# A change to a kernel

A Trainium2 kernel in Tile. Each change is traced through the code before it is run; then its result is given, and at the end why.

## The inputs

From the reference program:

~~~python
kernel_name = 'mk_adj_seq_d2_adj_512_4fa527'
~~~

The reference program's inputs, by name, type and shape:

~~~text
x: float32 [2708, 512]
adj: int32 [2708, 2708]
L0_gnn_Wq: float32 [512, 512]
L0_gnn_bq: float32 [512]
L0_gnn_Wk: float32 [512, 512]
L0_gnn_bk: float32 [512]
L0_gnn_Wv: float32 [512, 512]
L0_gnn_bv: float32 [512]
L0_gnn_Wo: float32 [512, 512]
L0_gnn_bo: float32 [512]
L0_gnn_W1: float32 [2048, 512]
L0_gnn_b1: float32 [2048]
L0_gnn_W2: float32 [512, 2048]
L0_gnn_b2: float32 [512]
L0_gnn_ln1_g: float32 [512]
L0_gnn_ln1_b: float32 [512]
L0_gnn_ln2_g: float32 [512]
L0_gnn_ln2_b: float32 [512]
L1_gnn_Wq: float32 [512, 512]
L1_gnn_bq: float32 [512]
L1_gnn_Wk: float32 [512, 512]
L1_gnn_bk: float32 [512]
L1_gnn_Wv: float32 [512, 512]
L1_gnn_bv: float32 [512]
L1_gnn_Wo: float32 [512, 512]
L1_gnn_bo: float32 [512]
L1_gnn_W1: float32 [2048, 512]
L1_gnn_b1: float32 [2048]
L1_gnn_W2: float32 [512, 2048]
L1_gnn_b2: float32 [512]
L1_gnn_ln1_g: float32 [512]
L1_gnn_ln1_b: float32 [512]
L1_gnn_ln2_g: float32 [512]
L1_gnn_ln2_b: float32 [512]
~~~

## The kernel

This version passes the check below. Parts that the changes do not touch are left out, as marked.

~~~python
from contextlib import ExitStack
import concourse.bass as bass
import concourse.tile as tile
from concourse import mybir
from concourse.masks import make_identity
from concourse._compat import with_exitstack
F32 = mybir.dt.float32
I32 = mybir.dt.int32
U16 = mybir.dt.uint16
BF16 = mybir.dt.bfloat16
AF = mybir.ActivationFunctionType
ALU = mybir.AluOpType
AX = mybir.AxisListType
PSUM = bass.MemoryType.PSUM
DRAM = bass.MemoryType.DRAM
P = 128
DM = 512
NH = 8
DK = DM // NH
FF = 2048
NC = DM // P
NP = NH // 2
NFC = FF // P
TB = 512
KB = 512
EPS = 1e-5
# ... lines 27 to 29 left out
LIST = 24
SEG = 247
# ... lines 32 to 35 left out
LAG = 3
# ... lines 37 to 39 left out
XB, XBS = 256, 11
# ... lines 41 to 58 left out
def by_rows(ctx: ExitStack, tc: tile.TileContext, x, xT, adj, layers, out):
    nc = tc.nc
    N = x.shape[0]
    NT = (N + P - 1) // P
    NKB = (N + KB - 1) // KB
    blocks = [(b, min(TB, N - b)) for b in range(0, N, TB)]
    const = ctx.enter_context(tc.tile_pool(name="const", bufs=1))
    big = ctx.enter_context(tc.tile_pool(name="big", bufs=1))
    dram = ctx.enter_context(tc.tile_pool(name="dram", bufs=1, space=DRAM))
    ident = const.tile([P, P], F32, name="ident")
    make_identity(nc, ident)
    mhalf = const.tile([P, 1], F32, name="mhalf")
# ... lines 71 to 77 left out
    def spread(pool, vec, name):
        t = pool.tile([P, DM], F32, name=name)
        nc.sync.dma_start(out=t, in_=vec.to_broadcast([P, DM]))
        return t
    def project(w, srcT):
        kT = big.tile([P, NP, N], F32, tag="kT", name="kT")
        v = big.tile([P, NT, DM], F32, tag="v", name="v")
        with tc.tile_pool(name="pw", bufs=1) as pw, tc.tile_pool(
            name="px", bufs=3
        ) as px, tc.tile_pool(name="pp", bufs=4, space=PSUM) as pp:
# ... lines 88 to 147 left out
    def attend(kT, v):
        with tc.tile_pool(name="aq", bufs=2) as aq, tc.tile_pool(
            name="am", bufs=2
        ) as am, tc.tile_pool(name="asc", bufs=4) as asc, tc.tile_pool(
            name="apt", bufs=6
        ) as apt, tc.tile_pool(name="asm", bufs=4) as asm, tc.tile_pool(
            name="ps_s", bufs=2, space=PSUM
        ) as ps_s, tc.tile_pool(name="ps_t", bufs=2, space=PSUM) as ps_t, tc.tile_pool(
# ... lines 156 to 202 left out
                nm = asm.tile([P, 2], F32, tag="nm", name="nm")
# ... lines 204 to 222 left out
                def flip(g):
                    pts = []
                    n = min(4, NT - g)
                    for a in range(2):
                        tp = ps_t.tile([P, 4, P], F32, tag="tp", name="tp")
                        for i in range(n):
                            nc.tensor.transpose(
                                tp[:, i, :r],
                                s[a][:r, (g + i) * P : (g + i + 1) * P],
                                ident[:r, :r],
                            )
                        pt = apt.tile([P, 4, P], F32, tag="pt", name="pt")
                        if a == 0:
                            nc.vector.tensor_copy(pt[:, :n, :r], tp[:, :n, :r])
                        else:
                            nc.scalar.copy(pt[:, :n, :r], tp[:, :n, :r])
                        pts.append(pt)
                    return g, n, pts
# ... lines 241 to 270 left out
            def finish(t, j, s, rb, ct):
                weigh(t, j, s, rb, ct)
                if j == NP - 1:
                    q0, r = t * P, min(P, N - t * P)
                    nc.sync.dma_start(out=chunked(cT_d)[:, :, q0 : q0 + r], in_=ct[:, :, :r])
# ... lines 276 to 287 left out
    def feed_forward(w, src, dst, dstT):
        w1 = big.tile([P, NC, FF], F32, tag="kT", name="w1")
        w2 = big.tile([P, NFC, DM], F32, tag="v", name="w2")
        with tc.tile_pool(name="fw", bufs=1) as fw, tc.tile_pool(
            name="fx", bufs=2
        ) as fx, tc.tile_pool(name="fh", bufs=NFC) as fh, tc.tile_pool(
            name="fs", bufs=4
        ) as fs, tc.tile_pool(name="ps_o", bufs=2, space=PSUM) as ps_o, tc.tile_pool(
            name="ps_t", bufs=2, space=PSUM
        ) as ps_t, tc.tile_pool(name="ps_f", bufs=3, space=PSUM) as ps_f:
# ... lines 298 to 326 left out
            e2 = spread(fw, w["ln2_b"], "e2")
            def norm(z, r, gain, shift):
                st = fs.tile([P, 6], F32, tag="st", name="st")
                nc.vector.bn_stats(st[:r], z[:r])
                mv = fs.tile([P, 2], F32, tag="mv", name="mv")
                nc.vector.bn_aggr(mv[:r], st[:r])
                va = fs.tile([P, 1], F32, tag="va", name="va")
                nc.vector.tensor_scalar(va[:r], mv[:r, 1:2], EPS, None, ALU.add)
                rd = fs.tile([P, 1], F32, tag="rd", name="rd")
                nc.gpsimd.tensor_tensor(rd[:r], va[:r], mhalf[:r], ALU.pow)
                nc.vector.tensor_scalar(
                    z[:r], z[:r], mv[:r, 0:1], rd[:r], ALU.subtract, ALU.mult
                )
                nc.vector.tensor_tensor(z[:r], z[:r], gain[:r], ALU.mult)
                nc.vector.tensor_tensor(z[:r], z[:r], shift[:r], ALU.add)
            def flip(z, r, to, t0):
                tp = ps_t.tile([P, NC, P], F32, tag="tp", name="tp")
                for c in range(NC):
                    nc.tensor.transpose(tp[:, c, :r], z[:r, c * P : (c + 1) * P], ident[:r, :r])
                nc.scalar.copy(to[:, :, t0 : t0 + r], tp[:, :, :r])
            def after_attention(i):
                b, bw = blocks[i]
                cg, xs = inputs.pop(i)
                hs = []
# ... lines 351 to 366 left out
            def turn(i, hs):
                b, bw = blocks[i]
                hT = fx.tile([P, NC, TB], F32, tag="hT", name="hT")
# ... lines 370 to 391 left out
            def finish(i, hs, fts):
                b, bw = blocks[i]
                oT = None
                if dstT is not None:
                    oT = fx.tile([P, NC, TB], F32, tag="cg", name="oT")
                for n, t0 in enumerate(range(0, bw, P)):
                    r = min(P, bw - t0)
                    ps = ps_o.tile([P, DM], F32, tag="po", name="po")
                    for f in range(NFC):
                        nc.tensor.matmul(
                            ps[:r],
                            fts[f][:, t0 : t0 + r],
                            w2[:, f, :],
                            start=(f == 0),
                            stop=(f == NFC - 1),
                        )
                    z = fs.tile([P, DM], F32, tag="z", name="z", bufs=3)
                    nc.vector.tensor_tensor(z[:r], ps[:r], hs[n][:r], ALU.add)
                    norm(z, r, g2, e2)
                    nc.sync.dma_start(out=dst[b + t0 : b + t0 + r, :], in_=z[:r])
                    if oT is not None:
                        flip(z, r, oT, t0)
                if oT is not None:
                    nc.sync.dma_start(out=chunked(dstT)[:, :, b : b + bw], in_=oT[:, :, :bw])
            hs = after_attention(0)
            hT = turn(0, hs)
            for i in range(len(blocks)):
                more = i + 1 < len(blocks)
# ... lines 420 to 423 left out
                if more:
                    hT = turn(i + 1, hs_next)
                finish(i, hs, fts)
                if more:
                    hs = hs_next
    for n, w in enumerate(layers):
        last = n == len(layers) - 1
# ... lines 431 to 434 left out
def by_edges(ctx: ExitStack, tc: tile.TileContext, x, xT, adj, layers, out, redo):
    nc = tc.nc
    N = x.shape[0]
    NT = (N + P - 1) // P
    LW = N - (NT - 1) * P
    NL = len(layers)
# ... lines 441 to 449 left out
    const = ctx.enter_context(tc.tile_pool(name="const", bufs=1))
    dram = ctx.enter_context(tc.tile_pool(name="dram", bufs=1, space=DRAM))
    wts = ctx.enter_context(tc.tile_pool(name="wts", bufs=1))
    rows = ctx.enter_context(tc.tile_pool(name="rows", bufs=1))
    small = ctx.enter_context(tc.tile_pool(name="small", bufs=4))
    dn = ctx.enter_context(tc.tile_pool(name="dn", bufs=2))
    ps_a = ctx.enter_context(tc.tile_pool(name="ps_a", bufs=1, space=PSUM))
    stage = ctx.enter_context(ExitStack())
    ps_f = ps = ps_s = None
    def places_of_psum(n, more=False):
# ... lines 460 to 462 left out
        ps = stage.enter_context(tc.tile_pool(name="ps", bufs=n, space=PSUM))
# ... lines 464 to 469 left out
    at = None
    ident = const.tile([P, P], F32, name="ident")
# ... lines 472 to 474 left out
    pr = ps.tile([P, DM], F32, tag="g", name="pr")
    for _ in range(WARM):
        nc.tensor.matmul(pr[:, :P], ones, ones, start=True, stop=True)
    mhalf = const.tile([P, 1], F32, name="mhalf")
# ... lines 479 to 483 left out
    ident_i = const.tile([P, NT], I32, name="ident_i")
# ... lines 485 to 490 left out
    xb_d = [None] + [dram.tile([N, DM], F32, name=f"xb_d{n}") for n in range(1, NL)]
# ... lines 492 to 495 left out
    def matrix(w, name, tag, by=None):
# ... lines 497 to 505 left out
    def row(w, name, tag=None):
# ... lines 507 to 509 left out
    def given_columns(w, by=nc.sync):
        cols = []
# ... lines 512 to 516 left out
    def lined(cols, by):
        pr = ps.tile([P, DM], F32, tag="g", name="pr")
        short = dn.tile([P, DM], F32, tag="row", name="short", bufs=3)
        for i, col in enumerate(cols):
# ... lines 521 to 529 left out
    def row_of(line, name, scale=None):
# ... lines 531 to 535 left out
    def project(xs, r, wm, name, other=False):
# ... lines 537 to 546 left out
    def rest(o, r):
        return [o[q * Q4 : q * Q4 + r] for q in range(1, 4)] if r <= Q4 else []
    def plus_rest(to, o, r, scale=None):
        for part in rest(o, r):
            if scale is None:
                nc.vector.tensor_tensor(to, part, to, ALU.add)
            else:
                nc.vector.scalar_tensor_tensor(to, part, scale, to, ALU.mult, ALU.add)
    def finish(steps):
        for _ in steps:
            pass
    def raw_columns(w, names, place):
        cols = []
        for i, name in enumerate(names):
# ... lines 561 to 567 stand in the diff
    def lists_of(pa):
        codes = [pa.tile([P, N], F32, tag=f"code{i}", name="code", bufs=1) for i in range(2)]
        def halves(code, kind, i):
# ... lines 571 to 580 left out
        nc.gpsimd.tensor_copy(diag, ident)
        parts = [(m, min(SEG, N - m)) for m in range(0, N, SEG)]
        eighth = pa.tile([P, NT, len(parts)], F32, tag="eighth", name="eighth", bufs=1)
# ... lines 584 to 607 left out
        by = pa.tile([P, LIST], F32, tag="by", name="by", bufs=1)
# ... lines 609 to 664 left out
        def counted():
# ... lines 666 to 683 left out
            b2, h2 = halved(before), halved(hot)
# ... lines 685 to 703 left out
            while step < LIST:
                nxt = pa.tile([P, LIST], F32, tag=f"run{k}", name=f"run{k}", bufs=1)
# ... lines 706 to 722 left out
        def ranked(hot, before, half):
            at = pa.tile([P, NT], F32, tag="at", name="at", bufs=1)
            for h in range(2):
                ts = slice(h * half, (h + 1) * half)
                pr = ps_a.tile([P, DM], F32, tag=f"a{h}", name="pr")
# ... lines 728 to 756 left out
            parts = []
            for h in range(2):
# ... lines 759 to 761 left out
                one = table[:, : half * P].rearrange("p (t c) -> p t c", c=P)
# ... lines 763 to 786 left out
        def inverted(parts):
            to = ps_a.tile([P, DM], F32, tag="a0", name="to")
# ... lines 789 to 807 left out
    def first(w, meanwhile):
        xg = []
        def load(by=nc.sync):
# ... lines 811 to 834 left out
        cols = given_columns(w, nc.scalar)
        wv = matrix(w, "Wv", "wv")
        pa = tc.tile_pool(name="pa", bufs=2)
        lists, counted, placing = lists_of(pa.__enter__())
        done, before = 0, None
# ... lines 840 to 878 left out
    def first_queries(bq, wq, parts, inverted, pa, tokens, last_keys, meanwhile):
# ... lines 880 to 896 left out
        for t in range(NT):
# ... lines 898 to 901 left out
            if t == 2:
# ... lines 903 to 905 left out
                at = ctx.enter_context(tc.tile_pool(name="at", bufs=2))
                for g in order[:3]:
                    own[g] = at.tile([P, DM], F32, tag="q", name="q", bufs=QB)
                to = dict(own)
# ... lines 910 to 940 left out
        xr = dn.tile([P, DM], F32, tag="row", name="xr", bufs=3)
        gather(xr[:r], x, ident_i[:r, g : g + 1])
        return xr
    def turned_own(g, xr):
        zT = dn.tile([P, NC, P], F32, tag="cT", name="zT", bufs=3)
# ... lines 946 to 952 left out
    def put(table, s, rows, group):
        move = nc.gpsimd.indirect_dma_start(
            out=table[:, :],
            out_offset=bass.IndirectOffsetOnAxis(ap=s, axis=0),
            in_=rows,
            in_offset=None,
            bounds_check=N - 1,
            oob_is_err=False,
        )
        tc.declare_no_dep(move.ins, group=group, reason="no two tokens have one place")
        tc.add_to_no_dep_group(group, move.ins)
        return move
# ... lines 965 to 982 left out
    def gather(to, table, s, most=N):
# ... lines 984 to 1005 left out
    class Tile:
        def __init__(self, g, q):
            self.g, self.r, self.q = g, size(g), q
            self.sc = at.tile([P, LIST, NH], F32, tag="sc", name="sc", bufs=2)
            self.p = at.tile([P, LIST, NH], F32, tag="p", name="p", bufs=2)
            self.acc = None
# ... lines 1012 to 1025 left out
        def weigh(self, kv, s0, c):
# ... lines 1027 to 1034 left out
            to = self.acc[:r] if s0 == 0 else kv[:r, :, DM:]
            for i in range(1, c):
                for h in range(NH):
                    hd = slice(h * DK, (h + 1) * DK)
                    nc.scalar.activation(
# ... lines 1040 to 1042 left out
                        scale=p[:r, s0 + i, h : h + 1],
# ... lines 1044 to 1054 left out
        def sums(self, peak):
# ... lines 1056 to 1069 left out
            su = small.tile([P, NH], F32, tag="su", name="su")
# ... lines 1071 to 1096 left out
    def loads(n):
        ready = []
        for g, s0, c in (chunk for g in order for chunk in chunks_of(g)):
            r = size(g)
            kv = rows_of_keys(n)
            for s in range(s0, s0 + c):
                load = gather(kv[:r, s - s0, :], kv_d[n], idx[:r, g, s : s + 1])
                for move in written[n]:
                    tc.add_manual_dep(
# ... lines 1106 to 1110 left out
                        reason="every row of keys is in its place",
                    )
                written[n].clear()
            ready.append(kv)
# ... lines 1115 to 1121 stand in the diff
        mv = small.tile([P, 2], F32, tag="mv", name="mv")
        nc.vector.bn_aggr(mv[:r], st[:r])
        va = small.tile([P, 1], F32, tag="va", name="va")
        nc.vector.tensor_scalar(va[:r], mv[:r, 1:2], EPS, None, ALU.add)
        rd = small.tile([P, 1], F32, tag="rd", name="rd")
        nc.gpsimd.tensor_tensor(rd[:r], va[:r], mhalf[:r], ALU.pow)
# ... lines 1128 to 1140 stand in the diff
            nc.tensor.transpose(tp[:, c, :r], z[:r, c * P : (c + 1) * P], ident[:r, :r])
        if shift is None:
            nc.scalar.copy(to, tp[:, :, :r])
            return
        for c in range(NC):
            nc.scalar.activation(
                to[:, c, :], tp[:, c, :r], AF.Identity, bias=shift[:, c : c + 1]
            )
    class Layer:
        def __init__(self, n, w):
            self.n, self.w, self.w1, self.w2, self.due = n, w, [], [], None
            self.apart, self.other = True, False
            self.stores = nc.sync
        def load_first(self):
            w = self.w
            self.wo = matrix(w, "Wo", "wo", nc.gpsimd if self.n == 0 else None)
            if self.n == 0:
                self.bo, place = row(w, "bo"), temp()
# ... lines 1159 to 1166 stand in the diff
            t = wts.tile([P, NC, 2 * P], F32, tag=f"w1_{j}", name="w1")
            by.dma_start(
                out=t, in_=chunked(self.w["W1"])[:, :, 2 * P * j : 2 * P * (j + 1)]
            )
            self.w1.append(t)
        def load_w2(self, j, by=nc.sync):
            t = wts.tile([P, 2, DM], F32, tag=f"w2_{j}", name="w2")
# ... lines 1174 to 1187 stand in the diff
            def sum_of(one, tag, other):
                t, u = row(w, one, tag), temp()
                nc.sync.dma_start(out=u, in_=other.to_broadcast([P, DM]))
                self.unsettled.append((t, u))
                return t
            if not part:
                self.e1b2 = sum_of("ln1_b", "e1b2", w["b2"])
                return
            self.g2 = row(w, "ln2_g")
            if self.n == NL - 1:
                self.e2 = row(w, "ln2_b", "e2")
            else:
                self.e2 = sum_of("ln2_b", "e2", layers[self.n + 1]["bo"])
        def load_next(self):
# ... lines 1202 to 1209 stand in the diff
                both = at.tile([P, SLOTS, DM], F32, tag="acc", name="zTs", bufs=2)
                places += [both[:, i] for i in range(SLOTS)]
            places += [at.tile([P, DM], F32, tag="cx", name="zTs", bufs=CXB) for _ in range(CXB)]
            places.append(temp())
            places = [place.rearrange("p (c t) -> p c t", c=NC) for place in places]
            for g, place in zip(tiles, places):
                nc.sync.dma_start(out=place, in_=zT_d[self.n][g])
            return list(zip(tiles, places))
        def two(self, tiles):
            both = dn.tile([P, 2, NC, P], F32, tag="hT", name="zTs", bufs=1)
# ... lines 1220 to 1222 left out
        def queries(self, tiles):
            zTs = []
            for i in range(len(tiles) + 1):
                while len(zTs) < min(i + 3, len(tiles)):
                    zT = dn.tile([P, NC, P], F32, tag="cT", name="zT", bufs=3)
# ... lines 1228 to 1234 left out
        def query(self, g, zT):
# ... lines 1236 to 1238 left out
            qs = dn.tile([P, DM], F32, tag="row", name="qs", bufs=3)
            nc.vector.scalar_tensor_tensor(
                qs[:r], q[:r], DK**-0.5, self.bq[:r], ALU.mult, ALU.add
            )
            plus_rest(qs[:r], q, r, DK**-0.5)
            self.kept()
            self.due = (g, qs)
        def kept(self):
            if self.due:
                g, qs = self.due
                r = size(g)
                self.stores.dma_start(out=q_d[self.n][g * P : g * P + r, :], in_=qs[:r])
            self.due = None
        def residuals(self, block):
            xbs = []
            for g in block:
                xb = dn.tile([P, DM], F32, tag="row", name="xb", bufs=3)
# ... lines 1256 to 1263 stand in the diff
                cT = dn.tile([P, NC, P], F32, tag="cT", name="cT", bufs=3)
                flip(cx, r, cT[:, :, :r], self.bv)
                cTs.append((g, r, cT))
            turn(block[0])
            xbs = xbs or self.residuals(block)
            yield
            if block == blocks[0]:
                turn(block[1])
                yield
            for i, xb in enumerate(xbs):
# ... lines 1274 to 1300 stand in the diff
                wide = [
                    at.tile([P, SLOTS, 2 * DM], F32, tag="kv", name="fts", bufs=KVB)
                    for _ in range(2)
                ]
                wide = [t.rearrange("p s (i w) -> p (s i) w", w=2 * P) for t in wide]
            def second(f, only=None, cols=slice(0, DM), to=None):
                c0 = 0
                for g, a in zip(block, accs):
                    a = a if to is None else to
                    r = size(g)
                    if only not in (None, g) or r <= Q4:
                        c0 += r
                        continue
                    nc.tensor.matmul(
                        a[:r, cols],
                        fts[f][:, c0 : c0 + r],
# ... lines 1317 to 1321 left out
            def quarters(f):
                c0 = 0
                for g, a in zip(block, accs):
# ... lines 1325 to 1334 left out
                    c0 += r
            for f in range(NFC):
                pf = ps_f.tile([P, DM], F32, tag="f", name="pf")
                for c in range(NC):
                    nc.tensor.matmul(
                        pf[:, :w],
                        self.w1[f // 2][:, c, f % 2 * P : f % 2 * P + P],
                        hT[:, c, :w],
# ... lines 1343 to 1345 left out
                if apart:
                    ft = wide[f // 8][:, f % 8, :]
                else:
# ... lines 1349 to 1354 stand in the diff
                    quarters(f)
                if apart and f % 4 == 0 and f:
                    quarters(f - 1)
                yield None
            if apart:
                for f in range(4):
                    second(f, block[1], slice(0, DM // 2))
                quarters(NFC - 1)
            for g in () if apart else block:
                for f in range(NFC - LAG, NFC):
                    second(f, g)
# ... lines 1366 to 1371 stand in the diff
                if apart and r > Q4:
                    st = small.tile([P, 2, 6], F32, tag="st2", name="st2", bufs=1)
                    for i in range(2):
                        cols = slice(i * DM // 2, (i + 1) * DM // 2)
                        if i:
                            a = ps_f.tile([P, DM], F32, tag="f", name="pf")
                        for f in range(0 if i else 4, NFC):
# ... lines 1379 to 1389 stand in the diff
        def prepared(self):
            place = wts.tile([P, NC, DM], F32, tag="wq", name="forms")
            place = place.rearrange("p c n -> p (c n)")
            W = 2 * P
            self.slots = [place[:, i * W : (i + 1) * W] for i in range(3)]
            sums = place[:, 3 * W : 6 * W].rearrange("p (two s t) -> p two s t", two=2, t=P)
            self.sums = [sums[:, i] for i in range(2)]
            self.other_slots = [place[:, i * W : (i + 1) * W] for i in range(3, 6)]
            self.more_fts = [place[:, i * W : (i + 1) * W] for i in (6, 7)]
# ... lines 1399 to 1417 left out
                j, i = n // 3 % (NFC // 2 - 1), (2, 0, 1)[n % 3]
                nc.sync.dma_start(out=self.slots[i], in_=form_d[j, i])
                self.asked += 1
# ... lines 1421 to 1427 stand in the diff
            def sums(j):
                f0, f1 = fts[2 * j], fts[2 * j + 1]
                s = self.sums[j % 2]
                nc.vector.tensor_tensor(s[:, 0], f1[:, P:], f0[:, P:], ALU.add)
                nc.vector.tensor_tensor(f0[:, P:], f0[:, :P], f0[:, P:], ALU.subtract)
# ... lines 1433 to 1438 stand in the diff
                for to, left, right, start, stop in (
                    (a1[:, L], f1[:, P:], t4, first, last),
                    (c0[:, R], s[:, 1], t2, first, False),
                    (c1[:, L], f0[:, P:], t3, first, False),
                    (c0[:, L], f0[:, :P], w[:, 0, L], False, last),
                    (a0[:, L], f1[:, :P], w[:, 1, L], first, False),
                    (c1[:, R], s[:, 0], w[:, 0, R], False, last),
                    (a0[:, R], s[:, 2], w[:, 1, R], False, last),
                ):
                    nc.tensor.matmul(to, left, right, start=start, stop=stop)
# ... lines 1449 to 1477 left out
            for cols in (L, R):
                for i in range(2):
                    f, w = 2 * J + i, self.w2[J]
                    nc.tensor.matmul(
                        a1[:, cols],
                        fts[f][:, P:],
                        w[:, i, cols],
# ... lines 1485 to 1488 left out
            zA, zB = hs
            u2 = dn.tile([P, W], F32, tag="ft", name="u2", bufs=4)
            u34 = dn.tile([P, DM], F32, tag="row", name="u34", bufs=3)
# ... lines 1492 to 1495 left out
            nc.scalar.copy(u2, c0[:, L])
            nc.vector.tensor_tensor(zA[:, L], u2, zA[:, L], ALU.add)
# ... lines 1498 to 1511 stand in the diff
            zTs = []
            def turn(i):
                g, z = block[i], zs[i]
                r = size(g)
# ... lines 1516 to 1522 stand in the diff
                turn(1)
            yield
            for i, (g, z) in enumerate(zip(block, zs)):
                r, zT = size(g), zTs[i]
                kv = kvs[:, i, :]
                k = project(lambda c: zT[:, c, :r], r, self.kv[0], "k")
                nc.vector.tensor_tensor(kv[:r, :DM], k[:r], self.bk[:r], ALU.add)
                plus_rest(kv[:r, :DM], k, r)
                if len(zTs) == 1:
                    turn(1)
                v = project(lambda c: zT[:, c, :r], r, self.kv[1], "v")
# ... lines 1534 to 1546 stand in the diff
    blocks += [(4, 13), (3, 14), (2, 15), (1, 16), (NT - 1, 0)]
    NB = len(blocks)
    order = [g for block in blocks for g in block]
    def attend(n, got):
        peak = small.tile([P, NT], F32, tag="peak", name="peak", bufs=1)
# ... lines 1552 to 1560 left out
        kv = next(loaded)
# ... lines 1562 to 1564 left out
        for k, step in enumerate(steps):
            if step:
                g, s0, c, i, last = step
# ... lines 1568 to 1595 left out
    def settled():
        held = small.tile([P, 1], F32, tag="held", name="held", bufs=1)
        nc.vector.tensor_reduce(held, flags, AX.X, ALU.min)
        yield
        pr = ps.tile([P, DM], F32, tag="g", name="pr")
# ... lines 1601 to 1618 left out
    got = {}
    ahead = attend(0, got)
    early = {}
# ... lines 1622 to 1626 left out
    def beside_queries(t):
# ... lines 1628 to 1635 left out
        if t > OWN + 1:
            advance(0.65)
        if t == NT - 10:
# ... lines 1639 to 1645 stand in the diff
            next(early[0])
            for _ in blocks[0]:
                next(early[0])
        if t == NT - 2:
            *_, early[0] = early[0]
            early[0] = early[0], now.turned(blocks[0], early[0])
    def temp():
        return dn.tile([P, DM], F32, tag="h", name="temp", bufs=4)
    first_queries(*first(layers[0], beside_keys), beside_queries)
    behind, pool = None, []
    for n in range(NL):
        last = n == NL - 1
        nxt = None if last else Layer(n + 1, layers[n + 1])
        if n > 0:
            streamed = now.queries(order[10:16])
            got = {}
            ahead = attend(n, got)
            for _ in range(2):
                now.query(*pool.pop(0))
            next(ahead)
            both = now.two(order[8:10])
            pool += [(g, both[:, i]) for i, g in enumerate(order[8:10])]
            next(streamed)
# ... lines 1669 to 1673 left out
            for i, _ in enumerate(streamed):
                if i == 1:
                    both = now.two(order[16:18])
                if i == 4:
                    now.stores = nc.sync
# ... lines 1679 to 1685 stand in the diff
            next(early[n])
            for _ in blocks[0]:
                next(early[n])
            streamed = now.queries(order[18 : 2 * AHEAD])
            next(streamed)
            now.query(order[17], both[:, 1])
            advance(0.6)
            next(streamed)
            advance(0.6)
            *_, hs = early[n]
            early[n] = hs, now.turned(blocks[0], hs)
            asking = now.queries(blocks[AHEAD])
            next(asking)
            finish(streamed)
# ... lines 1700 to 1706 stand in the diff
                asking = iter(())
            if n > 0 and 0 < k < NB - AHEAD:
                asking = now.queries(blocks[k + AHEAD])
# ... lines 1710 to 1714 left out
            if seven:
                working = now.feed_forward_by_seven(k, block, hs, hT)
            else:
                working = now.feed_forward(block, hs, hT)
# ... lines 1719 to 1737 stand in the diff
                    hT = now.turned(blocks[k + 1], hs_next)
                advance((PACE7 if seven else (PACE if k else PACES)[n])[f])
                if f in (0, 3, 7, 9) and (f or k):
                    next(asking, None)
# ... lines 1742 to 1748 left out
                if last and not more and f == 8:
                    checked()
                if last and not more and f == 10:
# ... lines 1752 to 1756 left out
                if not last:
# ... lines 1758 to 1761 left out
                    if (k, f) == (0, 13):
                        now.kv.append(matrix(nxt.w, "Wv", "wv", nc.scalar))
                    if (k, f) == (1, 0):
                        now.settle()
                        short = lined(now.cols, nc.sync)
                    if (k, f) == (NB - 1, 0):
                        places.clear()
                        now.wq = matrix(nxt.w, "Wq", "wq")
                    if (k, f) == (1, 2):
                        now.bk = row_of(short[0], "bk")
                        nxt.bq = row_of(short[1], "bq", DK**-0.5)
                if not last and not more:
                    if f % 2:
                        nxt.load_w1(f // 2)
                        if f > 2:
# ... lines 1777 to 1789 stand in the diff
        if not last:
            nxt.wq = now.wq
            for _ in range(2):
                nxt.query(*pool.pop(0))
                if len(pool) % 2:
                    next(behind)
            nxt.kept()
            for g in order[:2]:
                own[g] = asked(n + 1, g)
            finish(behind)
            behind = None
            now = nxt
    return again
def gnn_transformer(tc: tile.TileContext, x, xT, adj, layers, out):
    nc = tc.nc
    with tc.tile_pool(name="result", bufs=1) as result:
# ... lines 1806 to 1823 left out
        return nc.dram_tensor(name, a.shape, _mybir.dt.from_np(a.dtype), kind="ExternalInput").ap()
# ... lines 1825 to 1842 left out
~~~

## The check

Each version is built for the chip and then run in the instruction-level simulator with its race detector on. The run must end, and the outputs must be finite and agree with the reference within bounds. A version can fail by a data race, a semaphore race, a deadlock, NaN or inf, wrong values, a read of memory that it has not written, or a refusal by the build. The simulator fills memory that was never written with NaN and refuses most reads of bytes that still belong to an earlier tile. Tile gives a tile its slot at its first write; tiles of one tag take their slots in the order in which the code first writes them, while other ready work may be reordered; a deadlock over slots is found when the kernel is built.

## Change 1, to the kernel above

~~~diff
--- before.py
+++ after.py
@@ -561,7 +561,7 @@
             raw = place[:NC, i * P : (i + 1) * P]
             nc.sync.dma_start(out=raw, in_=w[name].rearrange("o (c p) -> (o c) p", p=P))
             t = small.tile([P, NC], F32, tag=name, name=name, bufs=1)
-            cols.append((t, raw, 1.0 if name == "bv" else -1.0))
+            cols.append((t, raw))
         return cols
     def size(g):
         return min(P, N - g * P)
@@ -1115,7 +1115,7 @@
             if len(ready) > EARLY:
                 yield ready.pop(0)
         yield from ready
-    def norm(z, r, gain, shift, st=None, between=None):
+    def norm(z, r, gain, shift=None, st=None):
         if st is None:
             st = small.tile([P, 6], F32, tag="st", name="st")
             nc.vector.bn_stats(st[:r], z[:r])
@@ -1128,13 +1128,49 @@
         nc.vector.scalar_tensor_tensor(
             z[:r], z[:r], mv[:r, 0:1], gain[:r], ALU.subtract, ALU.mult
         )
-        if between:
-            between()
+        if shift is None:
+            nc.vector.tensor_scalar(z[:r], z[:r], rd[:r], None, ALU.mult)
+            return
         nc.vector.scalar_tensor_tensor(z[:r], z[:r], rd[:r], shift[:r], ALU.mult, ALU.add)
-    def spread(z):
-        st = small.tile([P, 6], F32, tag="st", name="st")
-        nc.vector.bn_stats(st, z)
-        return st
+    class Norm:
+        def __init__(self, z, r, gain, junk):
+            self.z, self.r, self.gain, self.junk = z, r, gain, junk
+        def total(self, one, other):
+            r = self.r
+            su = small.tile([P, 1], F32, tag="zsum", name="zsum", bufs=2)
+            nc.vector.tensor_tensor_reduce(
+                out=self.z[:r],
+                in0=one,
+                in1=other,
+                scale=1.0,
+                scalar=0.0,
+                op0=ALU.add,
+                op1=ALU.add,
+                accum_out=su[:r],
+            )
+            self.nm = small.tile([P, 1], F32, tag="nm", name="nm", bufs=2)
+            nc.vector.tensor_scalar(self.nm[:r], su[:r], -1.0 / DM, None, ALU.mult)
+            return self
+        def squares(self):
+            r = self.r
+            self.sq = small.tile([P, 1], F32, tag="sq", name="sq", bufs=2)
+            nc.scalar.activation(
+                self.junk[:r], self.z[:r], AF.Square, bias=self.nm[:r], accum_out=self.sq[:r]
+            )
+        def centred(self):
+            r, z, nm = self.r, self.z, self.nm
+            va = small.tile([P, 1], F32, tag="va", name="va")
+            nc.gpsimd.tensor_scalar(va[:r], self.sq[:r], 1.0 / DM, EPS, ALU.mult, ALU.add)
+            self.rd = small.tile([P, 1], F32, tag="rd", name="rd")
+            nc.gpsimd.tensor_tensor(self.rd[:r], va[:r], mhalf[:r], ALU.pow)
+            nc.vector.scalar_tensor_tensor(
+                z[:r], z[:r], nm[:r], self.gain[:r], ALU.add, ALU.mult
+            )
+        def scaled(self):
+            r, z = self.r, self.z
+            nc.scalar.activation(z[:r], z[:r], AF.Copy, scale=self.rd[:r])
+    def added_row(z, r, row):
+        nc.gpsimd.dma_start(out=z[:r], in_=row[:r], accum_op=ALU.add)
     def flip(z, r, to, shift=None):
         tp = ps.tile([P, NC, P], F32, tag="g", name="tp")
         for c in range(NC):
@@ -1159,8 +1195,8 @@
             else:
                 place = dn.tile([P, DM], F32, tag="row", name="raw", bufs=3)
             self.g1 = row(w, "ln1_g")
-            self.unsettled = raw_columns(w, ("bv", "b2"), place)
-            self.bv, self.nb2 = [col[0] for col in self.unsettled]
+            self.unsettled = raw_columns(w, ("bv", "ln1_b"), place)
+            self.bv, self.e1 = [col[0] for col in self.unsettled]
             self.b1 = small.tile([P, NFC], F32, tag="b1", name="b1", bufs=2)
             nc.sync.dma_start(out=self.b1, in_=w["b1"])
         def load_w1(self, j, by=nc.sync):
@@ -1174,14 +1210,13 @@
             by.dma_start(out=t, in_=chunked(self.w["W2"])[:, 2 * j : 2 * j + 2, :])
             self.w2.append(t)
         def settle(self):
-            for t in self.unsettled:
-                if len(t) == 2:
-                    nc.vector.tensor_tensor(t[0], t[0], t[1], ALU.add)
+            for to, t in self.unsettled:
+                if t.shape[0] == P:
+                    nc.vector.tensor_tensor(to, to, t, ALU.add)
                     continue
-                to, raw, sign = t
                 pr = ps.tile([P, DM], F32, tag="g", name="pr")
-                nc.tensor.transpose(pr[:, :NC], raw, ident[:NC, :NC])
-                nc.vector.tensor_scalar(to, pr[:, :NC], sign, None, ALU.mult)
+                nc.tensor.transpose(pr[:, :NC], t, ident[:NC, :NC])
+                nc.vector.tensor_copy(to, pr[:, :NC])
             self.unsettled = []
         def load_second(self, part, temp):
             w = self.w
@@ -1202,8 +1237,8 @@
             nxt = layers[self.n + 1]
             self.cols = given_columns(nxt)
             place = dn.tile([P, DM], F32, tag="row", name="raw", bufs=3)
-            self.unsettled += raw_columns(nxt, ("bo",), place)
-            self.nbo = self.unsettled[-1][0]
+            self.unsettled += raw_columns(self.w, ("ln2_b",), place)
+            self.e2c = self.unsettled[-1][0]
         def preloaded(self, tiles, temp):
             places = []
             for _ in range(2):
@@ -1256,8 +1291,8 @@
                 fetch(self.n, xb, x if self.n == 0 else xb_d[self.n], g)
                 xbs.append(xb)
             return xbs
-        def attended(self, block, got, xbs=None):
-            cTs, hs = [], []
+        def attended(self, block, got, xbs=None, soon=False):
+            cTs, hs, norms = [], [], []
             def turn(g):
                 r = size(g)
                 cx = got.pop(g)
@@ -1274,27 +1309,40 @@
                 g, r, cT = cTs[i]
                 o = project(lambda c: cT[:, c, :r], r, self.wo, "o")
                 h = dn.tile([P, DM], F32, tag="h", name="h", bufs=4)
-                nc.vector.tensor_tensor(h[:r], o[:r], xb[:r], ALU.add)
-                plus_rest(h[:r], o, r)
-                if self.n == 0:
-                    nc.vector.tensor_tensor(h[:r], h[:r], self.bo[:r], ALU.add)
-                norm(h, r, self.g1, self.e1b2)
+                parts = [o[:r]] + rest(o, r)
+                last = xb[:r]
+                for part in parts if soon else parts[:-1]:
+                    nc.vector.tensor_tensor(h[:r], part, last, ALU.add)
+                    last = h[:r]
+                if soon:
+                    if self.n == 0 and block == blocks[0]:
+                        nc.vector.tensor_tensor(h[:r], h[:r], self.bo[:r], ALU.add)
+                    norm(h, r, self.g1)
+                else:
+                    norms.append(Norm(h, r, self.g1, xb).total(parts[-1], last))
                 hs.append(h)
                 if len(cTs) == 1:
                     turn(block[1])
+                for one in norms[-1:]:
+                    one.squares()
                 yield
+            for one in norms:
+                one.centred()
+            yield
+            for one in norms:
+                one.scaled()
             yield hs
         def turned(self, block, hs):
             hT = dn.tile([P, NC, 2 * P], F32, tag="hT", name="hT", bufs=1)
             c0 = 0
             for g, h in zip(block, hs):
                 r = size(g)
-                flip(h, r, hT[:, :, c0 : c0 + r], self.nb2)
+                flip(h, r, hT[:, :, c0 : c0 + r], self.e1)
                 c0 += r
             return hT
         def feed_forward(self, block, hs, hT):
             w = sum(size(g) for g in block)
-            accs = [ps_a.tile([P, DM], F32, tag=f"a{i}", name=f"a{i}") for i in range(len(block))]
+            accs = []
             fts = []
             apart = self.n == NL - 1 and block == blocks[-1]
             if apart:
@@ -1349,6 +1397,9 @@
                     ft = dn.tile([P, 2 * P], F32, tag="ft", name="ft", bufs=4)
                 nc.scalar.activation(ft[:, :w], pf[:, :w], AF.Relu, bias=self.b1[:, f : f + 1])
                 fts.append(ft)
+                if f == LAG:
+                    for i in range(len(block)):
+                        accs.append(ps_a.tile([P, DM], F32, tag=f"a{i}", name=f"a{i}"))
                 if f >= LAG and not apart:
                     second(f - LAG)
                 if not apart and f % 4 == 3 and f < NFC - 1:
@@ -1366,6 +1417,7 @@
                     if g == block[-1] and f == NFC - LAG:
                         quarters(NFC - 1)
             zs = []
+            soon = block == blocks[-1]
             for g, a, h in zip(block, accs, hs):
                 r = size(g)
                 z, st = h, None
@@ -1379,11 +1431,14 @@
                             second(f, g, cols, a)
                         nc.vector.tensor_tensor(z[:r, cols], a[:r, cols], h[:r, cols], ALU.add)
                         nc.vector.bn_stats(st[:r, i], z[:r, cols])
-                else:
+                elif soon:
                     nc.vector.tensor_tensor(z[:r], a[:r], h[:r], ALU.add)
                     plus_rest(z[:r], a, r)
-                norm(z, r, self.g2, self.e2, st)
-                if self.n == NL - 1:
+                else:
+                    zs.append(Norm(z, r, self.g2, a).total(a[:r], h[:r]))
+                    continue
+                norm(z, r, self.g2, self.e2 if apart else None, st)
+                if apart:
                     put(out, ident_i[:r, g : g + 1], z[:r], "out")
                 zs.append(z)
             yield zs
@@ -1421,7 +1476,7 @@
         def feed_forward_by_seven(self, k, block, hs, hT):
             J, W = NFC // 2 - 1, 2 * P
             L, R = slice(0, W), slice(W, DM)
-            a0, a1 = (ps_a.tile([P, DM], F32, tag=f"a{i}", name=f"a{i}") for i in range(2))
+            a0 = a1 = None
             c0, c1 = (ps_s.tile([P, DM], F32, tag=f"c{i}", name=f"c{i}") for i in range(2))
             fts = []
             base = 3 * J * (k - FORMED - 1)
@@ -1433,6 +1488,11 @@
                 nc.vector.tensor_tensor(s[:, 1], s[:, 0], f0[:, :P], ALU.subtract)
                 nc.vector.tensor_tensor(s[:, 2], f1[:, :P], s[:, 1], ALU.subtract)
             def products(j):
+                nonlocal a0, a1
+                if j == 0:
+                    a0, a1 = (
+                        ps_a.tile([P, DM], F32, tag=f"a{i}", name=f"a{i}") for i in range(2)
+                    )
                 f0, f1, w, s = fts[2 * j], fts[2 * j + 1], self.w2[j], self.sums[j % 2]
                 t2, t3, t4 = self.slots
                 first, last = j == 0, j == J - 1
@@ -1498,14 +1558,27 @@
             nc.vector.tensor_tensor(u2, c0[:, R], u2, ALU.add)
             nc.vector.tensor_tensor(pair(u34), pair(c1), twice(u2), ALU.add)
             nc.vector.tensor_tensor(zB[:, R], c1[:, R], zB[:, R], ALU.add)
-            nc.vector.tensor_tensor(zA, a0, zA, ALU.add)
-            nc.vector.tensor_tensor(zB, a1, zB, ALU.add)
             nc.vector.tensor_tensor(zA[:, R], u34[:, R], zA[:, R], ALU.add)
             nc.vector.tensor_tensor(pair(zB), pair(zB), twice(u34[:, L]), ALU.add)
-            stB = []
-            norm(zA, P, self.g2, self.e2, between=lambda: stB.append(spread(zB)))
-            norm(zB, P, self.g2, self.e2, stB[0])
-            yield list(hs)
+            yield [Norm(z, P, self.g2, a).total(a, z) for z, a in ((zA, a0), (zB, a1))]
+        def ended(self, block, norms):
+            for one in norms:
+                one.squares()
+                yield
+            for one in norms:
+                one.centred()
+            yield
+            for one in norms:
+                one.scaled()
+            yield
+            if self.n < NL - 1:
+                return
+            for one in norms:
+                added_row(one.z, one.r, self.e2)
+            yield
+            for g, one in zip(block, norms):
+                put(out, ident_i[: one.r, g : g + 1], one.z[: one.r], "out")
+            yield
         def keys_values(self, block, zs):
             n = self.n + 1
             kvs = at.tile([P, SLOTS, 2 * DM], F32, tag="kv", name="kvs", bufs=KVB)
@@ -1516,7 +1589,7 @@
                 zT = dn.tile([P, NC, P], F32, tag="cT", name="zT", bufs=3)
                 if r < P:
                     nc.gpsimd.memset(zT, 0.0)
-                flip(z, r, zT[:, :, :r], self.nbo)
+                flip(z, r, zT[:, :, :r], self.e2c)
                 zTs.append(zT)
             turn(0)
             if block != blocks[-1]:
@@ -1534,13 +1607,16 @@
                 nc.scalar.copy(kv[:r, DM:], v[:r])
                 plus_rest(kv[:r, DM:], v, r)
                 nc.sync.dma_start(out=zT_d[n][g], in_=zT)
-                nc.sync.dma_start(out=xb_d[n][g * P : g * P + r, :], in_=z[:r])
+                added_row(z, r, self.e2)
                 yield
             for i, g in enumerate(block):
                 r = size(g)
                 written[n].append(
                     put(kv_d[n], ident_i[:r, g : g + 1], kvs[:r, i, :], f"kv{n}")
                 )
+            for g, z in zip(block, zs):
+                r = size(g)
+                nc.sync.dma_start(out=xb_d[n][g * P : g * P + r, :], in_=z[:r])
             yield
     now = Layer(0, layers[0])
     blocks = [(20, 19), (18, 17), (8, 9), (7, 10), (6, 11), (5, 12)]
@@ -1639,7 +1715,7 @@
             early[0] = now.residuals(blocks[0])
         if t == NT - 8:
             until(blocks[0][0])
-            early[0] = now.attended(blocks[0], got, early[0])
+            early[0] = now.attended(blocks[0], got, early[0], True)
             next(early[0])
         if t == NT - 7:
             until(blocks[0][1])
@@ -1679,7 +1755,7 @@
                 if len(got) < 2 or i < 3:
                     advance(0.65)
             until(blocks[0][0])
-            early[n] = now.attended(blocks[0], got)
+            early[n] = now.attended(blocks[0], got, None, True)
             next(early[n])
             now.query(order[16], both[:, 0])
             until(blocks[0][1])
@@ -1700,7 +1776,7 @@
             now.apart = False
             now.load_w2(NFC // 2 - 1)
         hs, hT = early[n]
-        projecting = xbs = None
+        projecting = xbs = tail = None
         for k, block in enumerate(blocks):
             more = k + 1 < NB
             if k or n == 0:
@@ -1719,19 +1795,30 @@
             for f, zs in enumerate(working):
                 if f == NFC:
                     break
+                if f == 2:
+                    for g, h in zip(block, hs):
+                        added_row(h, size(g), now.e1b2)
+                if tail and f in (0, 1, 2, 3, 5, 8):
+                    next(tail, None)
                 if f in (5, 6, 7, 8) and behind:
                     next(behind)
                 if more and n == 0 and f == 5 + 2 * (k == 0):
                     xbs = now.residuals(blocks[k + 1])
-                if more and f == 10 + 2 * (k + n == 0):
+                if more and n == 0 and f == 8 + 2 * (k == 0):
+                    for g, xb in zip(blocks[k + 1], xbs):
+                        added_row(xb, size(g), now.bo)
+                soon = k + n == 0
+                if more and f == 10 + 2 * soon:
                     until(blocks[k + 1][0])
-                    projecting = now.attended(blocks[k + 1], got, xbs)
+                    projecting = now.attended(blocks[k + 1], got, xbs, soon)
                     xbs = None
                     next(projecting)
-                if more and f == 11 + 2 * (k + n == 0):
+                if more and f == 11 + 2 * soon:
                     until(blocks[k + 1][1])
                     next(projecting)
-                if more and f == 12 + 2 * (k + n == 0):
+                if more and (f == 12 or f == 13) and not soon:
+                    next(projecting)
+                if more and f == 14:
                     *_, hs_next = projecting
                 if more and f == NFC - 1:
                     finish(asking)
@@ -1777,13 +1864,15 @@
                             nxt.load_w2(f // 2 - 1)
                     if f == 6:
                         nxt.load_first()
+                    if f == 9:
                         nxt.load_second(0, temp)
                     if f == 13:
                         nxt.settle()
-                    if f == 7:
-                        finish(ahead)
+                    if f == 10:
                         pool += nxt.preloaded(order[:8], temp)
+            tail = now.ended(block, zs) if more else None
             if not last:
+                zs = [one.z for one in zs] if more else zs
                 behind = now.keys_values(block, zs)
             if more:
                 hs = hs_next
~~~

### Trace

1. Hunks in order.
   - raw_columns now gives pairs and drops the sign.
   - norm gets an optional shift and loses `between`; spread(z) is removed.
   - New class Norm: small tags zsum, nm, sq (bufs=2), va and rd. New added_row: an accumulating DMA on gpsimd.
   - load_first, settle and load_next now use columns ln1_b and ln2_b.
   - attended and turned take `soon`, Norm objects and e1.
   - feed_forward and feed_forward_by_seven ask for a0/a1 later and give Norm objects.
   - New generator ended. keys_values adds e2 by DMA and stores xb_d last.
   - Main loop: tail steps, bias adds, load_second(0) moved to f 9, preloaded moved to f 10, `finish(ahead)` removed.

2. Does the first residual keep its value? Before, h carried `ln1_b + b2` and the flip subtracted b2. Now h comes out of the norm bare, `flip(h, r, ..., self.e1)` adds ln1_b to the turned copy, and `if f == 2: ... added_row(h, size(g), now.e1b2)` adds ln1_b + b2 to h. The flip is traced earlier, so the accumulate is a later writer of bytes it reads, which Tile orders. h is next read at the block's end. Every block passes f 2 once. The sum is unchanged.

3. The second residual: the flip uses e2c (ln2_b), then `added_row(z, r, self.e2)` adds ln2_b + next bo, and z goes to xb_d. turn(1) is traced before z of tile 1 is added to, on both the `block != blocks[-1]` route and the `len(zTs) == 1` route. In the last layer, ended adds e2 (plain ln2_b) and then puts; the last block is `apart` and passes self.e2 to norm. Every tile gets it once.

4. bo in layer 0. Block 0 is called with soon True and adds it through `self.n == 0 and block == blocks[0]`. Block 1: residuals at f 7, added_row at f 10, attended at f 12. Later blocks: f 5, 8, 10. `until` and next(projecting) stand after the add in the loop body. None is added twice.

5. Generator counts. attended for a later block yields after the turn (f 10), tile 0 (f 11), tile 1 (f 12), centred (f 13), and hs, taken by `*_, hs_next = projecting` at f 14. With soon at k+n == 0: f 12, f 13, then the rest at f 14. Early block 0: turn, second turn, two tiles, then the star takes an empty step and hs. The last item is hs in each case, before turned is traced under the later f test.

6. Norm arithmetic. total gives z = one + other and su, nm = -su/512. Square with bias nm sums (z - mean)² into sq; va = sq/512 + EPS; rd = va^-0.5; z = (z + nm)·gain, then times rd. This is layer norm. centred is traced after both squares, so the in-place change cannot reach Square. Gain g1 is replaced from load_first at f 6 of the last block, whose own centred was at f 13 of the block before.

7. Operands. tensor_tensor_reduce has one PSUM input (o or a) and one SBUF input; the Trainium skill's PSUM page allows at most one PSUM tensor input on VectorE. Output over in1 is element for element. For the short tile, parts are three adds and then total(rest[2], h): one SBUF tensor, so no quadrant clash between SBUF inputs. Square writes fp32 into a, a 4-byte dtype as PSUM wants. GpSimd touches only va, sq, rd and mhalf, all SBUF. The accumulating DMA is issued from gpsimd, where the Trainium skill's DMA page places accumulate.

8. PSUM slots: a0/a1 have one slot each and are now held as junk into the next block. tail runs at f 0 and 1 with squares, the last access to each. New accs come at `f == LAG`, that is 3; the tail step precedes the next step of `working`. quarters(3) follows the append, in the same trip unless the block is `apart`. For the seven form, products(0) needs fts[3] and so cannot be before f 3. Its call is left out, but the data need fixes that bound. No wait circle is seen.

9. Slots of tag h, bufs=4. In block k+1: two z of block k, two hs, then two new h at f 11 and 12. z of block k is last read by the xb_d store, the fourth behind step at f 8 (steps f 5, 6, 7, 8), or by put at tail step f 8. Both are before f 11. In the last block, temp from load_second at f 9 and from preloaded at f 10 take the two slots freed at f 8. At the old f 6 and 7 they would have come before that store; the move matches.

10. ended against behind: squares f 0, 1, centred f 2, scaled f 3; behind flips first at f 5. In the last layer: add f 5, put f 8, and checked() stands after the tail step in the same trip. For the last block of a layer tail is None and zs are plain tiles from norm, matching `[one.z ...] if more else zs`.

11. Slots of small: nm, zsum and sq have two each. attended's pair is written at f 11, 12 and ends at f 13; the pair from the block's end lives until f 2. They alternate. Whether attend uses a small tag nm is left out.

12. Rows: e1b2 has one slot; nxt rewrites it at f 9 of the last block, after the f 2 add. e2 is now read by keys_values of the last block, up to `finish(behind)`. Where load_second(1) runs is left out; the printed last-block code calls only part 0 on nxt. Junk xb (tag row) ends at f 12. u34 comes later.

13. Does dropping `finish(ahead)` lose work? until(blocks[k+1][1]) for the last block asks for tile 0, last in order, so every cx exists before. The tail of attend is left out.

14. settle tells pairs apart by `t.shape[0] == P`: raw has 4 rows, temp 128. e2c is settled at (1, 0), first read at f 5 of k = 1. e1 has one slot, rewritten at settle f 13, after the last block's turned.

15. No fault is found. The riskiest new access is Square into the held accumulator bank, closed by the first write of the new accumulators coming after tail steps 0 and 1; next is e2's longer life, which rests partly on left-out lines. The forecast is a pass, with a remaining risk of a slot deadlock or a refused operand.

Verdict before the run: it passes the check (chance of passing: 80 in 100).

### Result

The version passed the check. It also gave the right result on a Trainium2 chip.

## Why change 1 passed

A near version deadlocked:

~~~text
DeadlockException: Deadlock detected!
Tile temp_8256 (needed by I-8257, InstDMACopy from kernel.py::1225) is waiting for a slot of tag 'h' of pool 'dn' (bufs=4); all of that tag's slots are held by h_7370, h_7413, h_7941, h_7988.
If the tiles on a line above must be live at the same time, raise bufs= for their tag or give some of them another tag.
  line 1920, in kernel: with _tile.TileContext(nc) as tc:
~~~

From that version to this one:

~~~diff
--- before.py
+++ after.py
@@ -1343,5 +1343,5 @@
         def feed_forward(self, block, hs, hT):
             w = sum(size(g) for g in block)
-            accs = [ps_a.tile([P, DM], F32, tag=f"a{i}", name=f"a{i}") for i in range(len(block))]
+            accs = []
             fts = []
             apart = self.n == NL - 1 and block == blocks[-1]
@@ -1398,4 +1398,7 @@
                 nc.scalar.activation(ft[:, :w], pf[:, :w], AF.Relu, bias=self.b1[:, f : f + 1])
                 fts.append(ft)
+                if f == LAG:
+                    for i in range(len(block)):
+                        accs.append(ps_a.tile([P, DM], F32, tag=f"a{i}", name=f"a{i}"))
                 if f >= LAG and not apart:
                     second(f - LAG)
@@ -1474,5 +1477,5 @@
             J, W = NFC // 2 - 1, 2 * P
             L, R = slice(0, W), slice(W, DM)
-            a0, a1 = (ps_a.tile([P, DM], F32, tag=f"a{i}", name=f"a{i}") for i in range(2))
+            a0 = a1 = None
             c0, c1 = (ps_s.tile([P, DM], F32, tag=f"c{i}", name=f"c{i}") for i in range(2))
             fts = []
@@ -1486,4 +1489,9 @@
                 nc.vector.tensor_tensor(s[:, 2], f1[:, :P], s[:, 1], ALU.subtract)
             def products(j):
+                nonlocal a0, a1
+                if j == 0:
+                    a0, a1 = (
+                        ps_a.tile([P, DM], F32, tag=f"a{i}", name=f"a{i}") for i in range(2)
+                    )
                 f0, f1, w, s = fts[2 * j], fts[2 * j + 1], self.w2[j], self.sums[j % 2]
                 t2, t3, t4 = self.slots
@@ -1857,9 +1865,9 @@
                     if f == 6:
                         nxt.load_first()
+                    if f == 9:
                         nxt.load_second(0, temp)
                     if f == 13:
                         nxt.settle()
-                    if f == 7:
-                        finish(ahead)
+                    if f == 10:
                         pool += nxt.preloaded(order[:8], temp)
             tail = now.ended(block, zs) if more else None
~~~

Four slots of tag `h` in pool `dn` were the tightest place. In a layer's last block two hold the previous block's z and two hold the current `hs`.

The change moves z's last read. The old `keys_values` stored to `xb_d` inside its per-tile loop, at f 6 and f 7, just ahead of that trip's `temp()` calls. Now that store follows both `put` calls, in the fourth step of `behind`, at f 8. `if f == 9:` and `if f == 10:` put the two `temp()` tiles after it.

The near version kept `load_second(0, temp)` at f 6. The message names `temp_8256`, needed by an `InstDMACopy` at kernel.py::1225. Counting from the diff headers, that is `nc.sync.dma_start(out=u, ...)` in `sum_of`. All four slots are held by h tiles, likely the two z and the two `hs`. The z stores are written later and also go out on `nc.sync`, so the load waits for a release that the code writes behind it. The message does not name the queue; that the shared queue holds the stores back is inferred.

The deciding rule is the message's: a tile waits until one of its tag's `bufs` slots is released. The code supplies the order. The `ps_a` lines that also differ concern another tag, and the message does not blame them.

The trace in hindsight. Step 9 decided it: it placed the store at f 8, the temps at f 9 and f 10, and said the old f 6 and f 7 would come too early, which the near version's message bears out for f 6.

Step 8 is false in "products(0) needs fts[3] and so cannot be before f 3". At j = 0 the code takes `fts[2 * j], fts[2 * j + 1]`, that is fts[0] and fts[1], so the data alone allow f 1. The call's place is left out.

The pass settles the doubts over slot deadlock and refused operands, including the accumulators in the seven form. Steps 11, 12 and 13 rested partly on left-out lines (attend's tags, `load_second(1)`, the tail of `attend`). The chip's right result agrees.

To carry over. When a change delays the last read of a tile, list every later first write under the same tag and check that each one that comes while all of that tag's other slots are held is written after that read, above all when the read and the waiting write are issued on the same queue.
